# A change to a kernel

A Trainium2 kernel in raw Bass. Each change is traced through the code before it is run; then its result is given, and at the end why.

## The inputs

From the reference program:

~~~python
kernel_name = 'mk_early_fusion_d1_tok_img512_r4_d4a8a2'
~~~

The reference program's inputs, by name, type and shape:

~~~text
x: float32 [4, 128, 112, 112]
txt: float32 [4, 128, 128]
L0_tok_conv_w: float32 [256, 640]
L0_tok_conv_b: float32 [256]
L0_tok_lin_w: float32 [128, 1024]
L0_tok_lin_b: float32 [128]
L0_attn_Wq: float32 [8, 128, 16]
L0_attn_Wk: float32 [8, 128, 16]
L0_attn_Wv: float32 [8, 128, 16]
L0_attn_bq: float32 [8, 16]
L0_attn_bk: float32 [8, 16]
L0_attn_bv: float32 [8, 16]
L0_attn_Wo: float32 [128, 128]
L0_attn_bo: float32 [128]
L0_ffn_Wq: float32 [1024, 128]
L0_ffn_bq: float32 [1024]
L0_ffn_keys: float32 [8, 2, 128, 64]
L0_ffn_w_down_embed: float32 [16384, 128]
L0_ffn_w_up_embed: float32 [16384, 128]
~~~

## The kernel

This version passes the check below. Parts that the changes do not touch are left out, as marked.

~~~python
from contextlib import ExitStack
import concourse.bass as bass
from concourse import mybir
F32 = mybir.dt.float32
BF16 = mybir.dt.bfloat16
U32 = mybir.dt.uint32
ACT = mybir.ActivationFunctionType
ALU = mybir.AluOpType
AX_X = mybir.AxisListType.X
P = 128
B, C, IMG = 4, 128, 112
D = 128
H, E = 8, 16
NP = IMG // 2
NTXT = 128
NTOK = NP * NP + NTXT
NT = -(-NTOK // P)
NPAD = NT * P
Q = 256
SUP = NPAD // Q
G_ALL = B * SUP
TAIL = NTOK - (NT - 1) * P
FH, TOPK, NE = 8, 8, 128
# ... lines 24 to 29 left out
TAPS = {}
# ... lines 31 to 34 left out
TAP_ORDER = sorted(TAPS, key=lambda t: (t[0] not in (0, 1)) or (t[1] not in (0, 1)))
PROWS = 8
NTOKSTEP = NP // PROWS
TSTEP = PROWS * NP
CH = 512
NCH = -(-NTOK // CH)
CW = [min(CH, NTOK - c * CH) for c in range(NCH)]
CT = [-(-w // P) for w in CW]
XCH = NT // 2
PER_R = H * 2 * NCH + 2 * 4
# ... lines 45 to 60 left out
PR = 4
PTOK = PR * NP
# ... lines 63 to 90 stand in the diff
SUMS_AT = {(2, 11): 0, (6, 11): 1}
TOP_AT = {(3, 3): 0, (7, 3): 1}
# ... lines 93 to 105 left out
ATT_DVE = 21
NORM_DVE = 17
# ... lines 108 to 114 stand in the diff
def zero(n):
    return isinstance(n, int) and n == 0
def weighed(g, n):
# ... lines 118 to 144 stand in the diff
        if h + later < H or ahead:
            chunks += [(h + later, start + sum(at[:p]) + i) for i in range(at[p])]
# ... lines 147 to 153 left out
class Tally:
    def __init__(self, per):
        self.per, self.base, self.k = per, 0, 0
    def begin(self, index):
        self.base, self.k = index * self.per, 0
# ... lines 159 to 161 left out
    def end(self):
        assert self.k == self.per, (self.k, self.per)
def early_fusion(nc, x, txt, conv_w, conv_b, lin_wt, lin_b, wq, wk, wv, bq, bk, bvo, wo,
                 ffn_wq, ffn_bq, ffn_keys_t, table, ident, sel_w, sel_v, part_masks, iota8, out):
    with ExitStack() as ctx:
        def sb(name, shape, dt):
            return ctx.enter_context(nc.sbuf_tensor(name, shape, dt))
        def sem(name):
            return ctx.enter_context(nc.semaphore(name))
        kst = sb("key_stack", [P, H, NPAD], BF16)
        vals_sb = sb("values", [P, H, NT * 17 + 15], F32)
# ... lines 173 to 180 left out
        wk_sb = sb("wk_sb", [P, D], F32)
        wv_sb = sb("wv_sb", [P, D], F32)
        wo_sb = sb("wo_sb", [P, D], F32)
        cols = sb("cols", [P, 4], F32)
        brow = sb("brow", [3, FH * 2 * NE + 2 * D], BF16)
        idf = sb("idf", [P, P], F32)
# ... lines 187 to 190 left out
        ones3 = sb("ones3", [3, P], BF16)
# ... lines 192 to 246 left out
        pt = sb("piece_t", [P, PTOK], F32)
        prow = sb("piece_rows", [P, 2, D], F32)
        pxrow = sb("piece_xrows", [P, 2, D], F32)
        pxt = sb("piece_xt", [P, PTOK], F32)
        pkey = sb("piece_keys", [P, PTOK], F32)
        pparts = sb("piece_parts", [P, 3, PTOK], BF16)
        pval = sb("piece_values", [P, 2, D], F32)
        qx = sb("query_tokens", [P, Q], F32)
        qwork = x2n[:, :, :].rearrange("p a d -> p (a d)")
# ... lines 256 to 261 stand in the diff
        v_dram = nc.dram_tensor("value_rows", [B * NPAD, D], F32, kind="Internal").ap()
        k_dram = nc.dram_tensor("k_parts", [2 * P, 3, CH], BF16, kind="Internal").ap()
        q_dram = nc.dram_tensor("q_parts", [P, 3, Q], BF16, kind="Internal").ap()
# ... lines 265 to 270 left out
        slab_in = [sem("slab_in0"), sem("slab_in1")]
        xt_kept = sem("xt_kept")
# ... lines 273 to 278 stand in the diff
        parts_stored = sem("piece_parts_stored")
        values_stored = sem("piece_values_stored")
        unit_normed = sem("unit_normed")
        unit_split = sem("unit_split")
        unit_norm_dve = sem("unit_norm_dve")
# ... lines 284 to 309 left out
        r_ready = sem("r_ready")
        r_free = sem("r_free")
# ... lines 312 to 317 left out
        ot_ready = sem("ot_ready")
        out_turned = sem("out_turned")
        out_normed = sem("out_normed")
# ... lines 321 to 350 left out
        def schedule(eng, setup, build, supertile):
# ... lines 352 to 369 stand in the diff
                supertile((B - 1) * SUP + s, B - 1, s, True, True, True, True, True, NONE, 0, 0, done)
            supertile(G_ALL - 1, B - 1, SUP - 1, True, True, True, True, False, NONE, 0, 0, done)
            supertile(G_ALL, None, None, False, True, True, False, False, NONE, 0, 0, done)
            supertile(G_ALL + 1, None, None, False, False, True, False, False, NONE, 0, 0, done)
        passed = {nc.vector: sem("passed_dve"), nc.gpsimd: sem("passed_pool"), nc.sync: sem("passed_sp")}
        def settled(eng):
            eng.sem_inc(passed[eng], 1)
        block = ctx.enter_context(nc.Block())
        @block.sync
        def _(sp):
# ... lines 380 to 416 left out
            def build(b):
# ... lines 418 to 442 left out
                for c in range(NCH):
# ... lines 444 to 447 left out
                    rows = h_dram[bass.ds(b * NPAD + c * CH, CT[c] * P), :]
# ... lines 449 to 463 left out
                sp.dma_start(xt_dram[:, 0:NPAD], h_t).then_inc(xt_kept, 16)
                for later in range(1, B):
                    pad = later * NPAD + NTOK
                    sp.dma_start(xt_dram[:, pad:pad + NPAD - NTOK], h_t[:, NTOK:NPAD]).then_inc(pads_kept, 16)
# ... lines 468 to 475 left out
                sp.wait_ge(pads_kept, 2 * (B - 1) * 16)
# ... lines 477 to 488 stand in the diff
                    sp.dma_start(out[bass.ds((g - 2) * Q + a * P, P), :], ostage[:, a, :]).then_inc(out_stored[a], 16)
                def load_piece(at):
                    rows = 2 * PR + 2
                    if isinstance(at, int):
                        lo, hi = max(0, 2 * PR * at - 1), min(IMG, 2 * PR * (at + 1) + 1)
                        sp.dma_start(pslab[:, lo - 2 * PR * at + 1:hi - 2 * PR * at + 1, :],
                                     x[bass.ds(b + 1, 1), :, lo:hi, :].rearrange("b c r w -> (b c) r w")).then_inc(piece_in, 16)
                    else:
                        sp.dma_start(pslab[:, :, :],
# ... lines 498 to 547 stand in the diff
                    sp.dma_start(qx[:, :], xt_dram[:, bass.ds((g + 1) * Q, Q)]).then_inc(qx_in, 16)
                def load_keys(m, image, h, lo, hi):
                    sp.wait_ge(x_ready, m * PER_X + (h + 1) * XCH)
                    settled(sp)
                    for r in range(NPART):
                        sp.dma_start(kst[r * E:(r + 1) * E, h, lo:hi],
                                     kp_dram[h * E:(h + 1) * E, KPART[r], bass.ds(image * NPAD + lo, hi - lo)]).then_inc(keys_in[h], 16)
                def load_values(m, image, h, t0, t1):
                    sp.wait_ge(pv_done, m * PER_W + (h + 1) * WCH)
                    settled(sp)
                    rows = v_dram[bass.ds(image * NPAD + t0 * P, (t1 - t0) * P), h * E:(h + 1) * E]
                    sp.dma_start(vh[:, h, t0:t1, 0:E], rows.rearrange("(t p) e -> p t e", p=P)).then_inc(values_in[h], 16)
# ... lines 560 to 565 left out
                for h in range(H):
                    if att and h == 0:
                        if taken:
                            place_queries(g, 3)
                        if fresh:
                            load_keys(g - 1, b, H - 1, 0, LATE_FROM)
                            load_late(g - 1, b, H - 1)
                            sp.wait_ge(rows_stored, b * IMAGE_UNITS * 16)
                            settled(sp)
                            sp.wait_ge(xt_stored, b * IMAGE_UNITS * 16)
                            settled(sp)
                        if swap:
                            sp.wait_ge(xt_stored, n * 16)
# ... lines 579 to 586 stand in the diff
                        sp.dma_start(hres[:, :, :], h_dram[bass.ds(g * Q, Q), :].rearrange("(t p) d -> p t d", p=P))\
                            .then_inc(hres_in, 16)
                        if fresh:
# ... lines 590 to 598 stand in the diff
                        place_queries(g + 1, h // 2 - 1)
                    if left and h in (2, 6):
                        store_out(h // 4)
                    if swap and h:
                        load_keys(g, b + 1, h - 1, 0, LATE_FROM)
                        if h == H - 2:
                            sp.wait_ge(parts_stored, (n + 2) * 16)
# ... lines 606 to 608 left out
                        if h == H - 1:
                            load_late(g, b + 1, H - 2)
                            sp.wait_ge(values_stored, (n + 2) * 16)
                            settled(sp)
                            for i in range(H - 2):
# ... lines 614 to 621 stand in the diff
        @block.gpsimd
        def _(pool):
            def gather(f, first_f, last_rows):
                for j in range(NPAIR):
# ... lines 626 to 631 left out
                    rows = last_rows if a else P
# ... lines 633 to 652 left out
        def _(act):
# ... lines 654 to 664 left out
            def build(b):
# ... lines 666 to 680 left out
                for c in range(NCH):
                    w, nt = CW[c], CT[c]
# ... lines 683 to 700 left out
                    act.activation(work_f[:, 0:w], MISC[:, 0:w], ACT.Identity, bias=cols[:, 1:2]).then_inc(kf_ready, 1)
# ... lines 702 to 707 left out
                    if w % P:
                        r = w % P
                        last.then_inc(v_copied, 1)
                        last = act.activation(v4[0:r, 4 * c + full, :, 0:E],
                                              PV[0:r, full * P:(full + 1) * P].rearrange("p (h e) -> p h e", e=E), ACT.Copy)
                    last.then_inc(v_copied, 1)
# ... lines 714 to 719 stand in the diff
                def scale_rows(j, f, i0, n):
                    for k in range(i0, i0 + n):
# ... lines 722 to 724 left out
                        act.activation(row, row, ACT.Copy, scale=gv[:, j % 2, k:k + 1]).then_inc(row_scaled, 1)
                def place_max(n, h):
                    act.wait_ge(max_turned, n * H + h + 1)
                    act.activation(qst[SHIFT:P, h, :], MISC[SHIFT:P, 0:Q], ACT.Copy).then_inc(max_placed, 1)
                def head_out(n, h):
# ... lines 730 to 732 left out
                    act.activation(o_t[:, :], PV[:, 0:Q], ACT.Copy).then_inc(ot_ready, 1)
# ... lines 734 to 738 left out
                for h in range(H):
# ... lines 740 to 742 left out
                    for p in range(XCH):
                        if att:
# ... lines 745 to 757 left out
                            if p == MAX_AT + 2:
                                if h < H - 1:
                                    place_max(g, h + 1)
                                elif ahead:
                                    place_max(g + 1, 0)
                        if sel and h == 1 and p == 3:
                            act.wait_ge(x2_turned, g)
                            act.activation(x2t, MISC[:, 0:Q], ACT.Copy).then_inc(x2t_ready, 1)
# ... lines 766 to 771 stand in the diff
                            scale_rows(j, f, done, SCALE_AT[p])
                            done += SCALE_AT[p]
                if att and not ahead:
# ... lines 775 to 778 left out
        def _(dve):
# ... lines 780 to 786 left out
            tus = Tally(UNIT_SPLIT)
            def setup():
                def step(ins):
# ... lines 790 to 808 left out
            def split(src, parts, w, tally_step):
                tally_step(dve.tensor_copy(parts[:, 0, 0:w], src))
                tally_step(dve.tensor_tensor(src, src, parts[:, 0, 0:w], ALU.subtract))
                tally_step(dve.tensor_copy(parts[:, 1, 0:w], src))
                return dve.tensor_tensor(parts[:, 2, 0:w], src, parts[:, 1, 0:w], ALU.subtract)
# ... lines 814 to 838 left out
            def build(b):
                tb.begin(b)
                def step(ins):
                    dve.wait_ge(build_dve, tb(ins.then_inc(build_dve, 1)))
                for c in range(NCH):
                    w, nt = CW[c], CT[c]
# ... lines 845 to 863 left out
                    split(work_f[:, 0:w], parts, w, step).then_inc(kparts_ready, 1)
                    if c == 1:
                        query_parts(0, qwork, lambda ins: dve.wait_ge(prep_dve, tp(ins.then_inc(prep_dve, 1))))
                dve.wait_ge(kparts_ready, (b + 1) * NCH)
# ... lines 868 to 878 stand in the diff
                    ins.then_inc(att_dve, 1)
# ... lines 880 to 943 left out
                def reduce(h, i):
                    a, c = i // NCH, i % NCH
                    at, turn = order.chunk(h, i)
                    dve.wait_ge(r_ready, at + 1)
                    dve.tensor_reduce(mxp[:, a, c:c + 1], ROWS[turn][:, 0:CW[c]], AX_X, ALU.max).then_inc(r_free, 1)
                def minus_max(h, step):
                    dve.wait_ge(r_free, order.chunk(h, 2 * NCH)[0])
# ... lines 951 to 956 left out
                def usstep(ins):
                    ins.then_inc(unit_split_dve, 1)
                    fill()
                    dve.wait_ge(unit_split_dve, tus(ins))
                def norm_step(slot, k):
# ... lines 962 to 975 stand in the diff
                            last = dve.bn_aggr(mv[0:m, t, :], st[0:m, t, :])
                    elif 1 < k < UNIT_NORM:
                        last = rsqrt_step(nt, k - 2)
                    elif k == UNIT_NORM:
                        for t in range(nt):
                            last = dve.tensor_scalar(pxrow[0:m, t, :], prow[0:m, t, :], mv[0:m, t, 0:1], ln[0:m, 3, t:t + 1],
# ... lines 982 to 1021 stand in the diff
                    step(dve.reciprocal(rcp[:, :, :], o3[:, :, E:E + 1]))
                    dve.tensor_tensor(o_n[:, :, h * E:(h + 1) * E], o3[:, :, 0:E], rcp[:, :, :].to_broadcast([P, 2, E]),
                                      ALU.mult).then_inc(out_normed, 1)
                def last_head(n):
                    tn.begin(n)
                    norm_head(n, H - 1, nstep)
                def layer_norm(n):
                    dve.wait_ge(hres_in, (n + 1) * 16)
                    dve.wait_ge(projected, n + 1)
                    dve.tensor_tensor(h1n[:, :, :], MISC[:, 0:Q].rearrange("p (a d) -> p a d", a=2), hres[:, :, :],
                                      ALU.add).then_inc(h1_summed, 1)
# ... lines 1033 to 1112 left out
                for h in range(H):
# ... lines 1114 to 1124 left out
                    for p in range(XCH):
# ... lines 1126 to 1147 left out
                        if sel and (h, p) in PICK_AT:
# ... lines 1149 to 1162 stand in the diff
                            gelu_val(vj, vf)
                        if left and h == 2 and p == 3:
# ... lines 1165 to 1181 left out
        def _(pe):
# ... lines 1183 to 1199 left out
            def build(b):
# ... lines 1201 to 1234 left out
                for c in range(NCH):
# ... lines 1236 to 1270 left out
                    if c == 1:
                        pe.wait_ge(kf_ready, 2)
                        pe.matmul(MISC[:, 0:Q], wq_sb[:, :], h_t[:, 0:Q], start=True, stop=True).then_inc(qp_ready, 1)
# ... lines 1274 to 1281 stand in the diff
                    for q in range(k0, k0 + n):
                        u = j * PAIR + q * QUAD
# ... lines 1284 to 1295 left out
                def row_chunk(h, i):
                    a, c = i // NCH, i % NCH
                    at, turn = order.chunk(h, i)
# ... lines 1299 to 1308 left out
                        pe.wait_ge(keys_in[head], b * 2 * NPART * 16)
                    if not (zero(m) and h == 0 and i < 3):
# ... lines 1311 to 1324 stand in the diff
                        j0, j1 = (1 if dx < 0 else 0), (NP - 1 if dx > 1 else NP)
# ... lines 1326 to 1354 stand in the diff
                    pe.wait_ge(x2t_ready, g)
                    scores = ROWS[turn]
                    pe.matmul(scores[:, :], x2t[:, a * P:(a + 1) * P], w_s[:, c4 * 512:(c4 + 1) * 512], start=True, stop=False)
                    pe.matmul(scores[:, :], ones3[:, :], brow[:, c4 * 512:(c4 + 1) * 512], start=False, stop=True)\
                        .then_inc(r_ready, 1)
# ... lines 1360 to 1398 left out
                for h in range(H):
# ... lines 1400 to 1406 left out
                    for p in range(XCH):
                        if att:
# ... lines 1409 to 1420 left out
                            if h < H - 1 or ahead:
                                nn, nh = (g, h + 1) if h < H - 1 else (g + 1, 0)
                                if p == MAX_AT + 2:
                                    if ahead and h == 1:
                                        pe.wait_ge(qparts_ready, g + 2)
                                    elif h:
                                        pe.wait_ge(out_normed, g * H + h)
                                    elif taken:
                                        pe.wait_ge(h1_summed, g)
                                    turn_max(nn, nh)
                            if h == 0 and taken:
                                if p == 3:
                                    turn_out(g - 1, H - 1)
# ... lines 1434 to 1436 left out
                                    project_out(g - 1)
                            if h and p == 4:
                                if h == 1 and sel:
                                    pe.wait_ge(x2t_ready, g)
                                turn_out(g, h - 1)
                            if ahead and h == 1 and p == 6:
                                pe.wait_ge(out_normed, g * H + h)
                                project(g + 1)
# ... lines 1445 to 1451 left out
                        if sel and h == 1 and p == 2:
                            pe.wait_ge(x2_ready, g)
                            for a in range(2):
                                last = pe.transpose(MISC[:, a * P:(a + 1) * P], x2n[:, a, :], idf[:, :])
# ... lines 1456 to 1470 stand in the diff
                        if busy:
                            ups(j, f, udone, UP_AT[p])
                            udone += UP_AT[p]
                if att and not ahead:
# ... lines 1475 to 1478 left out
                if att and not ahead:
                    pe.wait_ge(out_normed, g * H + H - 1)
# ... lines 1481 to 1523 left out
~~~

## The check

Each version is built for the chip and then run in the instruction-level simulator with its race detector on. The run must end, and the outputs must be finite and agree with the reference within bounds. A version can fail by a data race, a semaphore race, a deadlock, NaN or inf, wrong values, a read of memory that it has not written, or a refusal by the build. The simulator fills memory that was never written with NaN and refuses most reads of bytes that still belong to an earlier tile.

## Change 1, to the kernel above

~~~diff
--- before.py
+++ after.py
@@ -63,28 +63,30 @@
 PT = PTOK // 2
 NPIECE = NP // PR
 LATE_FROM = (NPIECE - 2) * PTOK
+CONVS = ("conv0", "conv1", "conv2")
+TAPS_AT = -(-len(TAPS) // len(CONVS))
+SHARED_BANK = CONVS + ("rows", "cols", "keys", "values")
+PIECE = {"conv0": (3, 1), "conv1": (3, 4), "conv2": (3, 7), "rows": (4, 1), "norm": (4, 3), "cols": (5, 0), "keys": (5, 2),
+         "split": (5, 9), "values": (6, 10)}
+TEXT = {"norm": (2, 0), "cols": (2, 10), "keys": (2, 12), "split": (3, 9), "values": (3, 11)}
 NONE = {}
-START1 = {3: (("conv", "a"),), 4: (("rows", "a"),), 5: (("cols", "a"),), 6: (("keys", "a"),),
-          7: (("values", "a", 0), ("values", "a", 1))}
-START2 = {0: (("conv", "a"),), 1: (("rows", "a"),), 2: (("cols", "a"), ("conv", "b")), 3: (("keys", "a"), ("rows", "b")),
-          4: (("values", "a", 0), ("values", "a", 1), ("cols", "b")), 5: (("keys", "b"),),
-          6: (("values", "b", 0), ("values", "b", 1), ("cols", "t")), 7: (("keys", "t"), ("values", "t", 0))}
-FIRST = {0: (("conv", "a"),), 1: (("rows", "a"),), 3: (("cols", "a"),), 4: (("keys", "a"),),
-         5: (("values", "a", 0), ("values", "a", 1)), 6: (("cols", "t"),), 7: (("keys", "t"), ("values", "t", 0))}
-TEXT_HEAD = 5
-ONE = {0: (("conv", "a"),), 1: (("rows", "a"),), 3: (("cols", "a"),), 4: (("keys", "a"),),
-       7: (("values", "a", 0), ("values", "a", 1))}
-LAST = {0: (("conv", "a"),), 1: (("rows", "a"), ("conv", "b")), 2: (("cols", "a"), ("rows", "b")), 3: (("keys", "a"),),
-        4: (("values", "a", 0), ("values", "a", 1), ("cols", "b")), 5: (("keys", "b"),),
-        6: (("values", "b", 0), ("values", "b", 1))}
-def slots(plan):
-    return [s for s in "abt" if any(job[1] == s for jobs in plan.values() for job in jobs)]
+ONE = {"a": PIECE}
+FIRST = {"t": TEXT, "a": PIECE}
+START2 = {"t": {"norm": (1, 0), "cols": (1, 10), "keys": (1, 12), "split": (2, 3), "values": (2, 4)},
+          "a": {"conv0": (2, 6), "conv1": (2, 9), "conv2": (2, 11), "rows": (3, 1), "norm": (3, 3), "cols": (4, 0), "keys": (4, 2),
+                "split": (4, 9), "values": (4, 10)},
+          "b": {"conv0": (5, 1), "conv1": (5, 4), "conv2": (5, 9), "rows": (6, 1), "norm": (6, 3), "cols": (7, 0), "keys": (7, 2),
+                "split": (7, 9), "values": (7, 10)}}
+LAST = {"a": {"conv0": (1, 1), "conv1": (1, 9), "conv2": (1, 11), "rows": (2, 1), "norm": (2, 3), "cols": (3, 0), "keys": (3, 2),
+              "split": (3, 9), "values": (3, 10)},
+        "b": {"conv0": (3, 4), "conv1": (3, 7), "conv2": (3, 12), "rows": (4, 2), "norm": (4, 4), "cols": (5, 0), "keys": (5, 2),
+              "split": (5, 9), "values": (5, 10)}}
 def jobs_of(plan):
-    return sum(len(jobs) for jobs in plan.values())
-JOBS = {"text": 3, "piece": 6}
+    return sorted((at, kind, slot) for slot, todo in plan.items() for kind, at in todo.items() if kind in SHARED_BANK)
+JOBS = {"text": 3, "piece": 4 + len(CONVS)}
 IMAGE_JOBS = JOBS["text"] + NPIECE * JOBS["piece"]
-assert IMAGE_JOBS % 3 == 0 and jobs_of(START1) + jobs_of(START2) + 9 * jobs_of(ONE) + jobs_of(LAST) == IMAGE_JOBS
-assert jobs_of(FIRST) + 11 * jobs_of(ONE) + jobs_of(LAST) == IMAGE_JOBS
+assert len(jobs_of(ONE)) + len(jobs_of(START2)) + 9 * len(jobs_of(ONE)) + len(jobs_of(LAST)) == IMAGE_JOBS
+assert len(jobs_of(FIRST)) + 11 * len(jobs_of(ONE)) + len(jobs_of(LAST)) == IMAGE_JOBS
 IMAGE_UNITS = NPIECE + 1
 SUB_HEADS = ((1, 2), (5, 6))
 SUB_AT = {(SUB_HEADS[a][c4 // 2], 8 + c4 % 2): (a, c4) for a in range(2) for c4 in range(4)}
@@ -108,7 +110,6 @@
 NPART = len(KPART)
 PREP_DVE = 6
 UNIT_NORM = 2 + RSQRT_STEPS
-NORM_BY = 8
 UNIT_SPLIT = 3
 SEL_DVE = 10
 PICK_DVE = 9
@@ -118,27 +119,38 @@
     if n < 0:
         return g * PER_W - WCH + (n + XCH) // 2 + 1
     return g * PER_W + n // XCH * WCH + n % XCH // 2 + 1
-def before(plan, h):
-    return 2 * NCH * h + 2 * sum(h > at + 1 for heads in SUB_HEADS for at in heads) + \
-        sum(len(jobs) for at, jobs in plan.items() if h > at + 1)
+def before(h):
+    return 2 * NCH * h + 2 * sum(h > at + 1 for heads in SUB_HEADS for at in heads)
+def later(at):
+    return (at[0], at[1] + 1) if at[1] + 1 < XCH else (at[0] + 1, 0)
 class Order:
-    def __init__(self, g, plan, jobs, att=True):
-        self.g, self.plan, self.att = g, plan, att
-        self.base = 0 if zero(g) else g * PER_R - 8 + jobs
+    def __init__(self, g, att=True):
+        self.g, self.att = g, att
+        self.base = 0 if zero(g) else g * PER_R - 8
     def chunk(self, h, i):
         if zero(self.g):
             return 2 * NCH * h + i, (2 * NCH * h + i) % 3
-        at = before(self.plan, h) + i
+        at = before(h) + i
         return self.base + at, (at - 8) % 3
     def sub(self, a, c4):
         if not self.att:
             return self.base + 4 * a + c4, (4 * a + c4 - 8) % 3
         return self.chunk(SUB_HEADS[a][c4 // 2] + 1, 2 * NCH + c4 % 2)
-    def job(self, kind, slot, part=0):
-        for at, jobs in self.plan.items():
-            for i, job in enumerate(jobs):
-                if job[:2] == (kind, slot) and (len(job) < 3 or job[2] == part):
-                    return self.chunk(at + 1, 2 * NCH + 2 * sum(at in heads for heads in SUB_HEADS) + i)
+class Pieces:
+    def __init__(self, plan, b, q, n, jobs):
+        self.plan, self.b, self.q, self.n, self.jobs = plan, b, q, n, jobs
+        self.order = [(kind, slot) for _, kind, slot in jobs_of(plan)]
+    def at(self, h, p):
+        return [(kind, slot) for slot, todo in self.plan.items() for kind, at in todo.items() if at == (h, p)]
+    def freed_at(self, h, p):
+        return [(kind, slot) for slot, todo in self.plan.items() for kind, at in todo.items()
+                if kind in SHARED_BANK and later(at) == (h, p)]
+    def job(self, kind, slot):
+        return self.jobs + self.order.index((kind, slot))
+    def unit(self, slot):
+        return self.n + list(self.plan).index(slot)
+    def piece(self, slot):
+        return self.q if slot == "a" else self.q + 1
 def row_chunks(h, p, ahead):
     chunks = []
     for later, at, start in ((1, R_LEAD, sum(R_EARLY)), (2, R_EARLY, 0)):
@@ -256,6 +268,7 @@
         bank = [ctx.enter_context(nc.psum_tensor(f"bank{i}", [P, 512], F32)) for i in range(8)]
         RB, XB, PV, UP, MISC = bank[0:2], bank[2:5], bank[5], bank[6], bank[7]
         ROWS, SCORES = bank[0:3], bank[3:5]
+        JOB = MISC[:, Q:2 * Q]
         h_dram = nc.dram_tensor("h_rows", [B * NPAD, D], F32, kind="Internal").ap()
         xt_dram = nc.dram_tensor("xt_cols", [P, B * NPAD], F32, kind="Internal").ap()
         kp_dram = nc.dram_tensor("key_cols", [P, 3, B * NPAD], BF16, kind="Internal").ap()
@@ -273,6 +286,8 @@
         pads_kept = sem("pads_kept")
         qx_in = sem("qx_in")
         piece_in = sem("piece_in")
+        job_ready = sem("job_ready")
+        job_free = sem("job_free")
         text_in = sem("text_in")
         rows_stored = sem("piece_rows_stored")
         xt_stored = sem("piece_xt_stored")
@@ -352,18 +367,18 @@
             setup()
             build(0)
             supertile(0, 0, 0, True, False, False, False, True, NONE, 0, 0, 0)
-            supertile(1, 0, 1, True, True, False, True, True, START1, 0, 0, 0)
-            supertile(2, 0, 2, True, True, True, True, True, START2, 1, 1, 6)
+            supertile(1, 0, 1, True, True, False, True, True, ONE, 0, 0, 0)
+            supertile(2, 0, 2, True, True, True, True, True, START2, 1, 1, JOBS["piece"])
             with eng.Fori(3, SUP - 1) as s:
-                supertile(s, 0, s, True, True, True, True, True, ONE, s, s + 1, 6 * s + 3)
-            supertile(SUP - 1, 0, SUP - 1, True, True, True, True, True, LAST, NPIECE - 2, NPIECE - 1, IMAGE_JOBS - 12)
+                supertile(s, 0, s, True, True, True, True, True, ONE, s, s + 1, JOBS["piece"] * s + JOBS["text"])
+            supertile(SUP - 1, 0, SUP - 1, True, True, True, True, True, LAST, NPIECE - 2, NPIECE - 1, IMAGE_JOBS - 2 * JOBS["piece"])
             with eng.Fori(1, B - 1) as b:
                 supertile(b * SUP, b, 0, True, True, True, True, True, FIRST, 0, b * IMAGE_UNITS, b * IMAGE_JOBS)
                 with eng.Fori(1, SUP - 1) as s:
                     supertile(b * SUP + s, b, s, True, True, True, True, True, ONE, s, b * IMAGE_UNITS + s + 1,
-                              b * IMAGE_JOBS + 6 * s + 3)
+                              b * IMAGE_JOBS + JOBS["piece"] * s + JOBS["text"])
                 supertile(b * SUP + SUP - 1, b, SUP - 1, True, True, True, True, True, LAST, NPIECE - 2,
-                          b * IMAGE_UNITS + NPIECE - 1, b * IMAGE_JOBS + IMAGE_JOBS - 12)
+                          b * IMAGE_UNITS + NPIECE - 1, b * IMAGE_JOBS + IMAGE_JOBS - 2 * JOBS["piece"])
             done = (B - 1) * IMAGE_JOBS
             supertile((B - 1) * SUP, B - 1, 0, True, True, True, True, True, NONE, 0, 0, done)
             with eng.Fori(1, SUP - 1) as s:
@@ -477,12 +492,9 @@
                 sp.wait_ge(xt_kept, 16)
                 settled(sp)
             def supertile(g, b, s, att, sel, left, taken, ahead, plan, q, n, jobs):
-                order = Order(g, plan, jobs, att)
-                unit = {slot: n + i for i, slot in enumerate(slots(plan))}
+                todo = Pieces(plan, b, q, n, jobs)
                 swap = plan is LAST
                 fresh = plan is FIRST or att and zero(s) and not zero(g)
-                def piece(slot):
-                    return q if slot == "a" else q + 1
                 def store_out(a):
                     sp.wait_ge(out_ready, (g - 2) * 2 + a + 1)
                     settled(sp)
@@ -498,50 +510,45 @@
                                      x[bass.ds(b + 1, 1), :, bass.ds(at * 2 * PR - 1, rows), :].rearrange("b c r w -> (b c) r w"))\
                             .then_inc(piece_in, 16)
                 def load_text():
-                    sp.wait_ge(rows_stored, unit["t"] * 16)
+                    sp.wait_ge(rows_stored, n * 16)
                     settled(sp)
-                    sp.wait_ge(unit_normed, unit["t"])
+                    sp.wait_ge(unit_normed, n)
                     settled(sp)
                     sp.dma_start(prow[:, 0, :], txt[bass.ds(b + 1, 1), :, :].rearrange("b t d -> (b t) d")).then_inc(text_in, 16)
                 def column(slot):
-                    return (b + 1) * NPAD + (NP * NP if slot == "t" else piece(slot) * PTOK)
-                def store_rows(slot):
-                    if slot == "t":
-                        sp.wait_ge(text_in, (b + 1) * 16)
-                        settled(sp)
-                        sp.dma_start(h_dram[bass.ds(column(slot), P), :], prow[:, 0, :]).then_inc(rows_stored, 16)
-                    else:
-                        sp.wait_ge(r_free, order.job("rows", slot)[0] + 1)
+                    return (b + 1) * NPAD + (NP * NP if slot == "t" else todo.piece(slot) * PTOK)
+                def store_text():
+                    sp.wait_ge(text_in, (b + 1) * 16)
+                    settled(sp)
+                    sp.dma_start(h_dram[bass.ds(column("t"), P), :], prow[:, 0, :]).then_inc(rows_stored, 16)
+                def passed_on(kind, slot):
+                    w = P if slot == "t" else PTOK
+                    if kind == CONVS[-1]:
+                        if not (swap and slot == "b"):
+                            sp.wait_ge(job_ready, todo.job(kind, slot) + 1)
+                            settled(sp)
+                            load_piece(todo.piece(slot) + 1)
+                    elif kind == "rows":
+                        sp.wait_ge(job_free, todo.job(kind, slot) + 1)
                         settled(sp)
                         sp.dma_start(h_dram[bass.ds(column(slot), PTOK), :].rearrange("(t p) d -> p t d", p=PT), prow[0:PT, :, :])\
                             .then_inc(rows_stored, 16)
-                def after(kind, slot, part=0):
-                    if kind == "conv":
-                        if not (swap and slot == "b"):
-                            sp.wait_ge(r_ready, order.job("conv", slot)[0] + 1)
-                            settled(sp)
-                            load_piece(piece(slot) + 1)
-                    elif kind == "rows":
-                        store_rows(slot)
                     elif kind == "cols":
-                        sp.wait_ge(r_free, order.job("cols", slot)[0] + 1)
+                        sp.wait_ge(job_free, todo.job(kind, slot) + 1)
                         settled(sp)
-                        w = P if slot == "t" else PTOK
                         sp.dma_start(xt_dram[:, bass.ds(column(slot), w)], pxt[:, 0:w]).then_inc(xt_stored, 16)
-                    elif kind == "keys":
-                        sp.wait_ge(unit_split, unit[slot] + 1)
+                    elif kind == "split":
+                        sp.wait_ge(unit_split, todo.unit(slot) + 1)
                         settled(sp)
-                        w = P if slot == "t" else PTOK
                         sp.dma_start(kp_dram[:, :, bass.ds(column(slot), w)], pparts[:, :, 0:w]).then_inc(parts_stored, 16)
-                    elif slot == "t":
-                        sp.wait_ge(r_free, order.job("values", slot)[0] + 1)
+                    elif kind == "values":
+                        sp.wait_ge(job_free, todo.job(kind, slot) + 1)
                         settled(sp)
-                        sp.dma_start(v_dram[bass.ds(column(slot), P), :], pval[:, 0, :]).then_inc(values_stored, 16)
-                    elif part:
-                        sp.wait_ge(r_free, order.job("values", slot, 1)[0] + 1)
-                        settled(sp)
-                        sp.dma_start(v_dram[bass.ds(column(slot), PTOK), :].rearrange("(t p) d -> p t d", p=PT), pval[0:PT, :, :])\
-                            .then_inc(values_stored, 16)
+                        if slot == "t":
+                            sp.dma_start(v_dram[bass.ds(column(slot), P), :], pval[:, 0, :]).then_inc(values_stored, 16)
+                        else:
+                            sp.dma_start(v_dram[bass.ds(column(slot), PTOK), :].rearrange("(t p) d -> p t d", p=PT), pval[0:PT, :, :])\
+                                .then_inc(values_stored, 16)
                 def load_queries():
                     sp.wait_ge(qp_ready, g + 1)
                     settled(sp)
@@ -579,8 +586,13 @@
                             settled(sp)
                         if ahead:
                             load_queries()
-                        if plan is START1 or plan is FIRST:
+                        if plan and zero(q):
+                            if not zero(b):
+                                sp.wait_ge(job_ready, jobs)
+                                settled(sp)
                             load_piece(0)
+                        if "t" in plan:
+                            load_text()
                         if not zero(g):
                             sp.wait_ge(h1_ready, g)
                             settled(sp)
@@ -590,9 +602,8 @@
                             for i in (H - 2, H - 1):
                                 load_values(g - 1, b, i, 0, LATE_FROM // P)
                                 load_late_values(g - 1, b, i)
-                    if "t" in unit and h == TEXT_HEAD:
-                        load_text()
-                        store_rows("t")
+                    if "t" in plan and h == 1:
+                        store_text()
                     if ahead and h == 1:
                         store_queries(g + 1)
                     if ahead and h in (2, 4, 6):
@@ -614,8 +625,9 @@
                                 load_late_values(g, b + 1, i)
                         if h >= 2:
                             load_values(g, b + 1, h - 2, 0, LATE_FROM // P)
-                    for job in plan.get(h, ()):
-                        after(*job)
+                    for p in range(XCH):
+                        for job in todo.at(h, p):
+                            passed_on(*job)
             schedule(sp, setup, build, supertile)
             for o in out_stored:
                 sp.wait_ge(o, 16 * G_ALL)
@@ -714,6 +726,33 @@
                 act.wait_ge(hrow_stored[0], dma_count(b, NCH - 1))
                 act.wait_ge(hrow_stored[1], dma_count(b, NCH - 2))
             def supertile(g, b, s, att, sel, left, taken, ahead, plan, q, n, jobs):
+                todo = Pieces(plan, b, q, n, jobs)
+                def free(kind, slot):
+                    m, w = (P, P) if slot == "t" else (PT, PTOK)
+                    u = todo.unit(slot)
+                    act.wait_ge(job_ready, todo.job(kind, slot) + 1)
+                    if kind == CONVS[0]:
+                        act.activation(pt[:, :], JOB[:, 0:PTOK], ACT.Identity, bias=cols[:, 2:3]).then_inc(job_free, 1)
+                    elif kind in CONVS:
+                        act.activation(pt[:, :], JOB[:, 0:PTOK], ACT.Copy).then_inc(job_free, 1)
+                    elif kind == "rows":
+                        if not zero(u):
+                            act.wait_ge(unit_normed, u)
+                            act.wait_ge(rows_stored, u * 16)
+                        act.activation(prow[0:PT, :, :].rearrange("p t d -> p (t d)"), JOB[0:PT, 0:2 * D], ACT.Copy).then_inc(job_free, 1)
+                    elif kind == "cols":
+                        if not zero(u):
+                            act.wait_ge(xt_stored, u * 16)
+                        act.activation(pxt[:, 0:w], JOB[:, 0:w], ACT.Copy).then_inc(job_free, 1)
+                    elif kind == "keys":
+                        if not zero(u):
+                            act.wait_ge(unit_split, u)
+                        act.activation(pkey[:, 0:w], JOB[:, 0:w], ACT.Identity, bias=cols[:, 1:2]).then_inc(job_free, 1)
+                    else:
+                        if not zero(u):
+                            act.wait_ge(values_stored, u * 16)
+                        nt = 1 if slot == "t" else 2
+                        act.activation(pval[0:m, 0:nt, :].rearrange("p t d -> p (t d)"), JOB[0:m, 0:nt * D], ACT.Copy).then_inc(job_free, 1)
                 def gexp(j, f):
                     act.wait_ge(z_ready, f * NPAIR + j + 1)
                     act.activation(ge[:, :], gz[:, 2, :], ACT.Exp, scale=-GELU_C).then_inc(e_ready, 1)
@@ -766,6 +805,8 @@
                         if sel and (h, p) in BEST_AT:
                             act.wait_ge(best_ready, (g - 1) * 2 + BEST_AT[h, p] + 1)
                             act.activation(wsm[:, 1, :, :], wsm[:, 0, :, :], ACT.Exp).then_inc(bexp_ready, 1)
+                        for job in todo.freed_at(h, p):
+                            free(*job)
                         if busy:
                             if p == 1:
                                 gexp(j, f)
@@ -868,11 +909,9 @@
                 settled(dve)
                 tb.end()
             def supertile(g, b, s, att, sel, left, taken, ahead, plan, q, n, jobs):
-                order = Order(g, plan, jobs, att)
-                unit = {slot: n + i for i, slot in enumerate(slots(plan))}
-                norms = {at if kind == "cols" else at + 1: slot for at, todo in plan.items() for kind, slot, *_ in todo
-                         if kind == "rows" or kind == "cols" and slot == "t"}
-                norming = [None, UNIT_NORM + 1]
+                order = Order(g, att)
+                todo = Pieces(plan, b, q, n, jobs)
+                norming = [None, UNIT_NORM + 1, 0]
                 if att:
                     ta.begin(g)
                 def step(ins):
@@ -962,14 +1001,16 @@
                     m, nt = (P, 1) if slot == "t" else (PT, 2)
                     if k == 0:
                         if slot == "t":
+                            dve.wait_ge(job_free, jobs)
+                            settled(dve)
                             dve.wait_ge(text_in, (b + 1) * 16)
                         else:
-                            dve.wait_ge(r_free, order.job("rows", slot)[0] + 1)
+                            dve.wait_ge(job_free, todo.job("rows", slot) + 1)
                         settled(dve)
                         for t in range(nt):
                             last = dve.bn_stats(st[0:m, t, :], prow[0:m, t, :])
                     else:
-                        dve.wait_ge(unit_norm_dve, unit[slot] * UNIT_NORM + k)
+                        dve.wait_ge(unit_norm_dve, todo.unit(slot) * UNIT_NORM + k)
                         settled(dve)
                     if k == 1:
                         for t in range(nt):
@@ -982,40 +1023,19 @@
                                                      ALU.subtract, ALU.mult)
                     last.then_inc(unit_norm_dve if k < UNIT_NORM else unit_normed, 1)
                 def norm_on():
-                    slot, k = norming
+                    slot, k, _ = norming
                     if k <= UNIT_NORM:
                         norm_step(slot, k)
                         norming[1] = k + 1
-                def job(kind, slot, part=0):
-                    at, turn = order.job(kind, slot, part)
-                    m, w = (P, P) if slot == "t" else (PT, PTOK)
-                    dve.wait_ge(r_ready, at + 1)
+                def split_keys(slot):
+                    u, w = todo.unit(slot), P if slot == "t" else PTOK
+                    tus.begin(u)
+                    dve.wait_ge(job_free, todo.job("keys", slot) + 1)
                     settled(dve)
-                    if kind == "conv":
-                        dve.tensor_scalar(pt[:, :], ROWS[turn][:, 0:PTOK], cols[:, 2:3], None, ALU.add).then_inc(r_free, 1)
-                    elif kind == "rows":
-                        if not zero(unit[slot]):
-                            dve.wait_ge(rows_stored, unit[slot] * 16)
-                        dve.tensor_copy(prow[0:PT, :, :].rearrange("p t d -> p (t d)"), ROWS[turn][0:PT, 0:2 * D]).then_inc(r_free, 1)
-                    elif kind == "cols":
-                        if not zero(unit[slot]):
-                            dve.wait_ge(xt_stored, unit[slot] * 16)
-                        dve.tensor_copy(pxt[:, 0:w], ROWS[turn][:, 0:w]).then_inc(r_free, 1)
-                    elif kind == "keys":
-                        tus.begin(unit[slot])
-                        if not zero(unit[slot]):
-                            dve.wait_ge(unit_split, unit[slot])
-                        dve.tensor_scalar(pkey[:, 0:w], ROWS[turn][:, 0:w], cols[:, 1:2], None, ALU.add).then_inc(r_free, 1)
-                        dve.wait_ge(r_free, at + 1)
-                        settled(dve)
-                        if not zero(unit[slot]):
-                            dve.wait_ge(parts_stored, unit[slot] * 16)
-                        split(pkey[:, 0:w], pparts, w, usstep).then_inc(unit_split, 1)
-                        tus.end()
-                    else:
-                        if part == 0 and not zero(unit[slot]):
-                            dve.wait_ge(values_stored, unit[slot] * 16)
-                        dve.tensor_copy(pval[0:m, part, :], ROWS[turn][0:m, 0:D]).then_inc(r_free, 1)
+                    if not zero(u):
+                        dve.wait_ge(parts_stored, u * 16)
+                    split(pkey[:, 0:w], pparts, w, usstep).then_inc(unit_split, 1)
+                    tus.end()
                 def norm_head(n, h, step):
                     dve.wait_ge(out_turned, n * H + h + 1)
                     o3 = MISC[:, 0:34].rearrange("p (a c) -> p a c", a=2)
@@ -1149,14 +1169,13 @@
                             pick(g - 1, *PICK_AT[h, p])
                         if sel and (h, p) in ROWS_AT:
                             table_rows(g - 1, ROWS_AT[h, p])
-                        if h in norms:
-                            if p == 0:
-                                norming[:] = [norms[h], 0]
-                            while norming[1] < min(2 * (p + 1), UNIT_NORM + 1) or p == NORM_BY and norming[1] <= UNIT_NORM:
-                                norm_on()
-                        if p == 9:
-                            for todo in plan.get(h, ()):
-                                job(*todo)
+                        for kind, slot in todo.at(h, p):
+                            if kind == "norm":
+                                norming[:] = [slot, 0, p]
+                            elif kind == "split":
+                                split_keys(slot)
+                        while norming[1] <= UNIT_NORM and norming[1] < 2 * (p + 1 - norming[2]):
+                            norm_on()
                         if valuing and p == 0:
                             gelu_arg(vj, vf)
                         if valuing and p == 2:
@@ -1274,8 +1293,8 @@
                 pe.wait_ge(kf_ready, (b + 1) * NCH)
                 pe.wait_ge(v_copied, (b + 1) * (NCH + 1))
             def supertile(g, b, s, att, sel, left, taken, ahead, plan, q, n, jobs):
-                order = Order(g, plan, jobs, att)
-                unit = {slot: n + i for i, slot in enumerate(slots(plan))}
+                order = Order(g, att)
+                todo = Pieces(plan, b, q, n, jobs)
                 swap = plan is LAST
                 fresh = plan is FIRST or att and zero(s) and not zero(g)
                 def ups(j, f, k0, n):
@@ -1311,14 +1330,15 @@
                         pe.wait_ge(r_free, at - 2)
                     pe.matmul(ROWS[turn][:, 0:CW[c]], qst[0:SROWS, head, a * P:(a + 1) * P], kst[0:SROWS, head, c * CH:c * CH + CW[c]],
                               start=True, stop=True).then_inc(r_ready, 1)
-                def conv(slot, k0, k1):
-                    at, turn = order.job("conv", slot)
-                    y = q if slot == "a" else q + 1
-                    if k0 == 0:
+                def conv(slot, step):
+                    y = todo.piece(slot)
+                    if step == 0:
                         pe.wait_ge(piece_in, (b * NPIECE + y + 1) * 16)
-                        pe.wait_ge(r_free, at - 2)
-                    ps = ROWS[turn][:, 0:PTOK].rearrange("p (i j) -> p i j", j=NP)
-                    for k in range(k0, k1):
+                    else:
+                        pe.matmul(JOB[:, 0:PTOK], idf[:, :], pt[:, :], start=True, stop=False)
+                    ps = JOB[:, 0:PTOK].rearrange("p (i j) -> p i j", j=NP)
+                    taps = range(step * TAPS_AT, min((step + 1) * TAPS_AT, len(TAP_ORDER)))
+                    for k in taps:
                         dy, dx = TAP_ORDER[k]
                         i0 = 1 if (zero(y) and dy < 0) else 0
                         i1 = PR - 1 if (isinstance(y, int) and y == NPIECE - 1 and dy > 1) else PR
@@ -1326,29 +1346,30 @@
                         r0, c0 = 2 * i0 + dy + 1, 2 * j0 + dx
                         last = pe.matmul(ps[:, i0:i1, j0:j1], w_tap[:, k, :],
                                          pslab[:, r0:r0 + 2 * (i1 - i0 - 1) + 1:2, c0:c0 + 2 * (j1 - j0 - 1) + 1:2],
-                                         start=(k == 0), stop=(k == len(TAP_ORDER) - 1))
-                    if k1 == len(TAP_ORDER):
-                        last.then_inc(r_ready, 1)
-                def job(kind, slot, part=0):
-                    at, turn = order.job(kind, slot, part)
+                                         start=(k == 0), stop=(k == taps[-1]))
+                    return last
+                def job(kind, slot):
                     m, w, nt = (P, P, 1) if slot == "t" else (PT, PTOK, 2)
-                    pe.wait_ge(r_free, at - 2)
-                    if kind == "rows":
-                        pe.wait_ge(r_free, order.job("conv", slot)[0] + 1)
+                    at = todo.job(kind, slot)
+                    if not zero(at):
+                        pe.wait_ge(job_free, at)
+                    if kind in CONVS:
+                        last = conv(slot, CONVS.index(kind))
+                    elif kind == "rows":
                         for t in range(nt):
-                            last = pe.transpose(ROWS[turn][0:m, t * D:(t + 1) * D], pt[:, t * m:(t + 1) * m], idf[:, :])
+                            last = pe.transpose(JOB[0:m, t * D:(t + 1) * D], pt[:, t * m:(t + 1) * m], idf[:, :])
                     elif kind == "cols":
-                        pe.wait_ge(unit_normed, unit[slot] + 1)
+                        pe.wait_ge(unit_normed, todo.unit(slot) + 1)
                         for t in range(nt):
-                            last = pe.transpose(ROWS[turn][:, t * m:(t + 1) * m], pxrow[0:m, t, :], idf[0:m, 0:m])
+                            last = pe.transpose(JOB[:, t * m:(t + 1) * m], pxrow[0:m, t, :], idf[0:m, 0:m])
                     elif kind == "keys":
-                        pe.wait_ge(r_free, order.job("cols", slot)[0] + 1)
-                        last = pe.matmul(ROWS[turn][:, 0:w], wk_sb[:, :], pxt[:, 0:w], start=True, stop=True)
+                        last = pe.matmul(JOB[:, 0:w], wk_sb[:, :], pxt[:, 0:w], start=True, stop=True)
                     else:
-                        pe.matmul(ROWS[turn][0:m, 0:D], pxt[:, part * m:(part + 1) * m], wv_sb[:, :], start=True, stop=False)
-                        last = pe.matmul(ROWS[turn][0:m, 0:D], ones3[:, 0:m], brow[:, FH * 2 * NE:FH * 2 * NE + D],
-                                         start=False, stop=True)
-                    last.then_inc(r_ready, 1)
+                        for t in range(nt):
+                            pe.matmul(JOB[0:m, t * D:(t + 1) * D], pxt[:, t * m:(t + 1) * m], wv_sb[:, :], start=True, stop=False)
+                            last = pe.matmul(JOB[0:m, t * D:(t + 1) * D], ones3[:, 0:m], brow[:, FH * 2 * NE:FH * 2 * NE + D],
+                                             start=False, stop=True)
+                    last.then_inc(job_ready, 1)
                 def sub_chunk(a, c4):
                     at, turn = order.sub(a, c4)
                     pe.wait_ge(r_free, at - 2)
@@ -1456,15 +1477,9 @@
                             last.then_inc(x2_turned, 1)
                         if sel and (h, p + 1) in SUB_AT:
                             sub_chunk(*SUB_AT[h, p + 1])
-                        if h in plan and p in (8, 9):
-                            taps = len(TAP_ORDER) // 2 if plan[h][0][0] == "conv" else 0
-                            if p == 8 and taps:
-                                conv(plan[h][0][1], 0, taps)
-                            for todo in plan[h] if p == 9 else ():
-                                if todo[0] == "conv":
-                                    conv(todo[1], taps if todo is plan[h][0] else 0, len(TAP_ORDER))
-                                else:
-                                    job(*todo)
+                        for kind, slot in todo.at(h, p):
+                            if kind in SHARED_BANK:
+                                job(kind, slot)
                         if trail:
                             ups(jt, ft, late, UP_LATE[p])
                             late += UP_LATE[p]
~~~

### Trace

1. The diff, hunk by hunk.
- Constants: START1 and `slots` go. Plans become slot -> kind -> (h, p). Convolution splits into conv0, conv1 and conv2, and JOBS["piece"] becomes 7.
- `NORM_BY` goes. `before` and `Order` lose the job terms. `later` and `Pieces` are new.
- PSUM: `JOB = MISC[:, Q:2 * Q]`, the upper half of bank 7.
- Semaphores `job_ready` and `job_free` are added.
- `schedule`: job bases become 7s+3 and IMAGE_JOBS-14.
- SP: `load_text`, `store_text` and `passed_on` change, along with where pieces and text load.
- ACT: new `free` copies JOB to pt, prow, pxt, pkey and pval.
- DVE: piece copies go. The key split stays, now in `split_keys`, and norm pacing changes.
- PE: `conv` and `job` write JOB instead of ROWS.

2. Job and unit counts. NTOK = 3264, NT = 26, XCH = 13, NCH = 7, NPIECE = 14. IMAGE_JOBS = 3 + 98 = 101. Supertile 1 uses jobs 0..6 and START2 uses 7..23. At s=3 the base is 7*3+3 = 24, and at s=11 it is 80, ending at 87. LAST has base 101-14 = 87 and ends at 101. For b=1, FIRST has base 101 and 10 jobs, and s=1 has base 101+10. Both asserts hold: 7+17+63+14 = 101 and 10+77+14 = 101. Units: START1 uses 0, START2 uses 1, 2, 3, s=3 uses 4, and LAST uses 13 and 14. These agree.

3. Does the row rotation still close without jobs? PER_R = 8*14+8 = 120, divisible by 3. For g=1 the base is 112. Chunk i has turn (i-8)%3 = (112+i)%3, the true absolute index. The lead into g+1 uses `before(8)` = 120, and base+120 is the next base. `r_free, at - 2` frees index at-3, the same bank. For g=0, chunk(8, i) is 112+i, which equals base(1)+i. The rotation closes.

4. Is one job in JOB at a time? PE waits `pe.wait_ge(job_free, at)` and increments `job_ready`. ACT waits `job_ready ... + 1`, copies and increments `job_free`. Only PE increments the one and only ACT the other, in `jobs_of` order. `freed_at` uses the next slot, and (1,12) becomes (2,0). LAST interleaves as (3,0) cols a, (3,2) keys a, (3,4) conv0 b, (3,7) conv1 b, (3,10) values a, (3,12) conv2 b, (4,2) rows b. Both engines walk that same order, and every gap is at least two slots. No two increments can meet one wait wrongly.

5. Does the split convolution sum correctly? Step 0 starts with k=0, a tap with dy and dx in {0,1}. For it i0=0, i1=PR, j0=0 and j1=NP, so all 224 columns are written. ACT stores sum+bias to pt. Steps 1 and 2 begin with `idf` times pt, start=True, over all 224 columns, then add taps with start=False since k>0. Bias enters once. The Trainium skill (PSUM page) says `first_mm` clears written bits over the whole bank, so a MISC matmul inside a group would break it. PE issues each group contiguously and reloads pt between groups, so no other start falls inside. The open sum lives in SBUF between jobs. This closes.

6. Do the start flags harm MISC[:, 0:Q]? They clear bits but not data. The printed MISC users of a supertile (`turn_max`, the x2 transposes, `turn_out`, `project`, `project_out`) each write complete results in one call as far as printed, and the bytes survive a JOB start. `values` opens t=0, closes it, then opens t=1 at other columns, so t=0 data stays.

7. SBUF reuse, buffer by buffer.
- pt: ACT overwrites it only after `job_ready` of the group that read it.
- prow: ACT waits `unit_normed >= u` and `rows_stored >= 16u`. The text DMA waits the same two at n.
- pxrow: DVE writes it at the last norm step. For a piece, k=0 waited for rows u to be freed. PE issued cols u-1 before rows u, and `job_ready` follows its completion. For text, `dve.wait_ge(job_free, jobs)` covers the previous cols, which is what that wait is for.
- pxt: `xt_stored` guards the DMA read, and prior keys and values are earlier PE jobs.
- pkey: `unit_split >= u`. pparts: `parts_stored`. pval: `values_stored`.
- pslab: reload waits for `job_ready` of conv2. For b>0, piece 0 waits `job_ready >= jobs`.
All close.

8. Does the norm finish? At start slot 3, pacing allows 2 steps per slot: p=3 gives 2, and p=12 gives 20. LAST b starts at 4 and gets 18 by p=12. In the next head the bound turns negative, so an unfinished norm would stall. RSQRT_STEPS is left out. The layer norm's steps on `norm_dve` plus a reciprocal are counted by NORM_DVE = 17, and by its printed pieces it seems to hold the same root steps, which suggests UNIT_NORM+1 <= 18. START2's text norm from (1,0) has 20 steps before cols at (1,10). This probably closes.

9. Deadlock? PE (5,0) cols waits for DVE work of head 4, which trails PE. PE (5,2) keys waits for ACT's (5,1). For that copy ACT needs PE output from (5,0) and, for u not zero, `xt_stored` from the earlier units. SP at h=0 loads text after `load_queries`, whose `qp_ready >= g+1` is met by the projection of g in the previous supertile. So `text_in` can arrive before DVE's (1,0). Late keys need `parts_stored (n+2)*16` at h=6, and both splits ((3,9) and (5,9)) are passed on by h=5. Late values need theirs at h=7, and (5,10) is passed on at h=5. No cycle appears.

10. Bank 7 is now shared in time. At (3,4) PE runs `turn_out(g, 2)`, then conv1 at once: five fp32 matmuls of up to 224 columns into JOB. DVE's `norm_head` reads `MISC[:, 0:34]` after `out_turned`. Is the conv ordered after that read? Its only printed wait is `job_free`, already met by conv0. The bytes are disjoint (columns 0..33 against 256..479), so no byte race exists. By the Trainium skill's PSUM page a TensorE write and a VectorE read on one bank and quadrant at the same moment collide on the chip. The printed lines do not exclude the overlap. The reverse case, ACT reading JOB while PE writes MISC, is also unordered. Whether the simulator reports disjoint columns of one bank is not settled by the printed text. This stays the one open danger.

11. Legality: JOB is read by ACT and written by PE in fp32. Each output is at most 256 columns within one bank. The transpose of [PT, D] uses `idf[0:m, 0:m]`, and PT = 112 is within 128 partitions. All are allowed. No SBUF grows.

12. Weighing. Counts, rotation, accumulation, buffer reuse and wait order all close. The riskiest new access is PE's conv1 write to JOB beside DVE's read of MISC. By bytes it closes on `JOB = MISC[:, Q:2 * Q]`, but by bank it does not. A pass is forecast, with a bank conflict (B) as the main alternative.

Verdict before the run: it passes the check (chance of passing: 62 in 100).

### Result

The version failed with a data race.

~~~text
PsumBankConflict: PSUM bank conflict (core 0): PE WRITE(bank7) and the earlier Activation READ(bank7) both use PSUM bank 7, partitions 0-31, and nothing orders them: the earlier instruction is Activation instruction #220 and engine PE is only synchronized with Activation instructions through #219.
Prior Instruction I-5106 : ACT Activation wait:S[job_ready]>=1 out=[dt.float32@piece_t_set:[[224, 128], [1, 224]]] in=[dt.float32@bank7_set+256:[[512, 128], [1, 224]], dt.float32@cols_set+2:[[4, 128], [1, 1]], 1, 0] func=ActivationFunctionType.Identity  update:S[job_free]++1
Current Instruction I-28204 :  PE Matmult wait:S[ot_ready]>=11 out=[dt.float32@bank7_set:[[512, 128], [1, 17]]] in=[dt.float32@selv_set:[[17, 128], [1, 17]], dt.float32@o_t_set:[[256, 128], [1, 128]]] start_tensor_calc=True stop_tensor_calc=True tile_size=(128, 128) tile_position=(0, 0) 
~~~

## Trying a fix

Step 10's reverse case: I-5106 is conv0's `free` (`bank7_set+256`, `job_ready>=1`, Activation #220); I-28204 is `turn_out(1, 2)` (`ot_ready>=11`), with PE synchronized only through #219. `JOB` set it off. Repair both directions: `job_free` before MISC writes, MISC readers before jobs.

~~~diff
--- before.py
+++ after.py
@@ -67,5 +67,5 @@
 TAPS_AT = -(-len(TAPS) // len(CONVS))
 SHARED_BANK = CONVS + ("rows", "cols", "keys", "values")
-PIECE = {"conv0": (3, 1), "conv1": (3, 4), "conv2": (3, 7), "rows": (4, 1), "norm": (4, 3), "cols": (5, 0), "keys": (5, 2),
+PIECE = {"conv0": (3, 1), "conv1": (3, 6), "conv2": (3, 9), "rows": (4, 1), "norm": (4, 3), "cols": (5, 0), "keys": (5, 2),
          "split": (5, 9), "values": (6, 10)}
 TEXT = {"norm": (2, 0), "cols": (2, 10), "keys": (2, 12), "split": (3, 9), "values": (3, 11)}
@@ -73,12 +73,12 @@
 ONE = {"a": PIECE}
 FIRST = {"t": TEXT, "a": PIECE}
-START2 = {"t": {"norm": (1, 0), "cols": (1, 10), "keys": (1, 12), "split": (2, 3), "values": (2, 4)},
+START2 = {"t": {"norm": (1, 0), "cols": (1, 10), "keys": (1, 12), "split": (2, 3), "values": (2, 1)},
           "a": {"conv0": (2, 6), "conv1": (2, 9), "conv2": (2, 11), "rows": (3, 1), "norm": (3, 3), "cols": (4, 0), "keys": (4, 2),
                 "split": (4, 9), "values": (4, 10)},
-          "b": {"conv0": (5, 1), "conv1": (5, 4), "conv2": (5, 9), "rows": (6, 1), "norm": (6, 3), "cols": (7, 0), "keys": (7, 2),
+          "b": {"conv0": (5, 1), "conv1": (5, 6), "conv2": (5, 9), "rows": (6, 1), "norm": (6, 3), "cols": (7, 0), "keys": (7, 2),
                 "split": (7, 9), "values": (7, 10)}}
 LAST = {"a": {"conv0": (1, 1), "conv1": (1, 9), "conv2": (1, 11), "rows": (2, 1), "norm": (2, 3), "cols": (3, 0), "keys": (3, 2),
               "split": (3, 9), "values": (3, 10)},
-        "b": {"conv0": (3, 4), "conv1": (3, 7), "conv2": (3, 12), "rows": (4, 2), "norm": (4, 4), "cols": (5, 0), "keys": (5, 2),
+        "b": {"conv0": (3, 6), "conv1": (3, 8), "conv2": (3, 12), "rows": (4, 2), "norm": (4, 4), "cols": (5, 0), "keys": (5, 2),
               "split": (5, 9), "values": (5, 10)}}
 def jobs_of(plan):
@@ -148,4 +148,6 @@
     def job(self, kind, slot):
         return self.jobs + self.order.index((kind, slot))
+    def begun(self, h, p):
+        return self.jobs + sum(at < (h, p) for at, _, _ in jobs_of(self.plan))
     def unit(self, slot):
         return self.n + list(self.plan).index(slot)
@@ -795,4 +797,6 @@
                             if taken and h == 0 and p == 6:
                                 heads_copy(g - 1)
+                            for job in todo.freed_at(h, p):
+                                free(*job)
                             if p == MAX_AT + 2:
                                 if h < H - 1:
@@ -806,6 +810,4 @@
                             act.wait_ge(best_ready, (g - 1) * 2 + BEST_AT[h, p] + 1)
                             act.activation(wsm[:, 1, :, :], wsm[:, 0, :, :], ACT.Exp).then_inc(bexp_ready, 1)
-                        for job in todo.freed_at(h, p):
-                            free(*job)
                         if busy:
                             if p == 1:
@@ -1349,4 +1351,8 @@
                                          start=(k == 0), stop=(k == taps[-1]))
                     return last
+                def bank_free(h, p):
+                    count = todo.begun(h, p)
+                    if not zero(count):
+                        pe.wait_ge(job_free, count)
                 def job(kind, slot):
                     m, w, nt = (P, P, 1) if slot == "t" else (PT, PTOK, 2)
@@ -1449,7 +1455,9 @@
                                     elif taken:
                                         pe.wait_ge(h1_summed, g)
+                                    bank_free(h, p)
                                     turn_max(nn, nh)
                             if h == 0 and taken:
                                 if p == 3:
+                                    bank_free(h, p)
                                     turn_out(g - 1, H - 1)
                                 if p == 6:
@@ -1458,4 +1466,5 @@
                                     project_out(g - 1)
                             if h and p == 4:
+                                bank_free(h, p)
                                 if h == 1 and sel:
                                     pe.wait_ge(x2t_ready, g)
@@ -1473,4 +1482,5 @@
                         if sel and h == 1 and p == 2:
                             pe.wait_ge(x2_ready, g)
+                            bank_free(h, p)
                             for a in range(2):
                                 last = pe.transpose(MISC[:, a * P:(a + 1) * P], x2n[:, a, :], idf[:, :])
@@ -1480,4 +1490,12 @@
                         for kind, slot in todo.at(h, p):
                             if kind in SHARED_BANK:
+                                if p >= MAX_AT + 2:
+                                    pe.wait_ge(max_placed, g * H + h + 2)
+                                elif p > 4 and h == 1:
+                                    pe.wait_ge(qparts_ready, g + 2)
+                                elif p > 4:
+                                    pe.wait_ge(out_normed, g * H + h)
+                                else:
+                                    pe.wait_ge(max_placed, g * H + h + 1)
                                 job(kind, slot)
                         if trail:
~~~

PE becomes the single hand-over point of bank 7: printed MISC writes count every earlier job as freed, and jobs count the last MISC reader. Jobs leave slot 4, where the `norm_head` read is pending; `free` precedes `place_max`, so `turn_max` cannot wait in a circle. Risks: the value of `MAX_AT`, the count of `max_placed`, left-out MISC users, and a stall hidden by the first fault. These make a pass likely but not sure. Chance of passing: 64 in 100.

The patched version passed the check.

The run confirms, in the simulator only and not on a chip, that the patch cures the conflict: completion waits now order the hand-overs of bank 7. No run tested the moved slots or the earlier `free` alone. `project` and `project_out` got no `bank_free` of their own: no job stands between them and the `bank_free` before the preceding `turn_out`. The `qparts_ready` wait and the value of `MAX_AT` rest on left-out lines.

## Why change 1 failed

By the Trainium skill's PSUM page, software must guard bank × quadrant, not address: a TensorE write against a ScalarE read collides even at disjoint columns. A chip would be harmed whenever the two overlap: the run ends with status 1004, and the colliding read mostly returns wrong data. Before the change, piece jobs lay in ROWS under `r_free`, away from bank 7.

The trace in hindsight. The forecast before the run was wrong. Step 10 came to the place, stopped there, did not follow `ot_ready` against the copy at (3, 2), and treated disjoint columns as perhaps acceptable to the simulator. Step 12 then counted wait order among the things that close, though step 10 had left both directions on bank 7 unordered, and ranked that overlap below a pass.

Step 10's forward case, conv1 against DVE's `MISC[:, 0:34]`, is a likely second fault (not run separately). The patched version moves conv1 of `PIECE` to (3, 6), behind a wait on `out_normed`.

Step 6 tested only flags and bytes, not simultaneous access. Step 2's "START1" is a removed plan; supertile 1 uses `ONE`.

To carry over. When a change moves results into the unused half of a PSUM bank, check every other engine's access to that bank and quadrant, in both directions, for a completion wait. Disjoint columns rule out a race on the bytes, not a bank collision.
